# A change to a kernel

A Trainium2 kernel in Tile for eight cores. Each change is traced through the code before it is run; then its result is given, and at the end why.

## The inputs

From the reference program:

~~~python
kernel_name = 'mk_seq_postln_d1_jaxref_r4_fa5f1f'
~~~

The reference program's inputs, by name, type and shape, before any split over the cores:

~~~text
L0_attn_x: bfloat16 [8, 1024, 256]
L0_attn_Wq: bfloat16 [256, 256]
L0_attn_bq: bfloat16 [256]
L0_attn_Wdown: bfloat16 [256, 64]
L0_attn_bdown: bfloat16 [64]
L0_attn_Wup: bfloat16 [64, 512]
L0_attn_bup: bfloat16 [512]
L0_attn_Wout: bfloat16 [256, 256]
L0_attn_bout: bfloat16 [256]
L0_ffn_w_router: bfloat16 [256]
L0_ffn_W1: bfloat16 [256, 1024]
L0_ffn_b1: bfloat16 [1024]
L0_ffn_W2: bfloat16 [1024, 256]
L0_ffn_b2: bfloat16 [256]
~~~

## The kernel

This version passes the check below.

~~~python
import numpy as np
import concourse.bass as bass
import concourse.tile as tile
from concourse import mybir
from concourse.replica_groups import get_cc_xor_peer_info
F32 = mybir.dt.float32
BF16 = mybir.dt.bfloat16
ALU = mybir.AluOpType
ACTF = mybir.ActivationFunctionType
AX = mybir.AxisListType
ENG = mybir.EngineType
NB = 8
D = 256
H = 16
F = 1024
GROUPS = ((0, 1, 2, 3), (4, 5, 6, 7))
def input_shard_spec():
    return {"L0_attn_x": (None, ("core_a", "core_b", "hbm"), None)}
def kernel(tc, ins, outs):
    nc = tc.nc
    x = ins["L0_attn_x"]
    out = outs[0]
    from contextlib import ExitStack
    with ExitStack() as es:
        es.enter_context(tc.manual_schedule(engines={ENG.PE, ENG.Activation, ENG.DVE, ENG.Pool, ENG.SP}))
        const = es.enter_context(tc.tile_pool(name="const", bufs=1))
        work = es.enter_context(tc.tile_pool(name="work", bufs=2))
        keep = es.enter_context(tc.tile_pool(name="keep", bufs=1))
        small = es.enter_context(tc.tile_pool(name="small", bufs=4))
        ps = es.enter_context(tc.tile_pool(name="ps", bufs=1, space=bass.MemoryType.PSUM))
        x_sb = keep.tile([128, NB, D], BF16, name="x_sb")
        x1 = keep.tile([128, NB, D], BF16, name="x1")
        x1t = keep.tile([128, 2, NB * 128], BF16, name="x1t")
        score = keep.tile([128, NB], F32, name="score")
        sig = keep.tile([128, NB], F32, name="sig")
        wsel = keep.tile([128, NB], F32, name="wsel")
        srow = keep.tile([1, NB, 128], F32, name="srow")
        sgall = keep.tile([NB, 8, 128], F32, name="sgall")
        sgat = [sgall[b:b + 1] for b in range(NB)]
        zout = keep.tile([128, NB, D], BF16, name="zout")
        land = [keep.tile([128, 8, D], BF16, name=f"land{b}") for b in range(NB)]
        wdown = const.tile([128, 2, 64], BF16, name="wdown")
        wup = const.tile([64, 512], BF16, name="wup")
        wq = const.tile([128, 2, D], BF16, name="wq")
        wout = const.tile([128, 2, D], BF16, name="wout")
        rows = const.tile([1, 6, 512], BF16, name="rows")
        bdown = const.tile([64, 1], BF16, name="bdown")
        wr_b = const.tile([128, D], BF16, name="wr_b")
        wr_c = const.tile([128, 2], BF16, name="wr_c")
        w1 = const.tile([128, 2, F], BF16, name="w1")
        w2 = const.tile([128, 8, D], BF16, name="w2")
        b1c = const.tile([128, 8], BF16, name="b1c")
        nc.sync.dma_start(out=wdown[:], in_=ins["L0_attn_Wdown"][:, :].rearrange("(k p) c -> p k c", p=128))
        nc.scalar.dma_start(out=wup[:], in_=ins["L0_attn_Wup"][:, :])
        nc.sync.dma_start(out=x_sb[:, 0:1, :], in_=x[0:1, :, :].rearrange("b t d -> t b d"))
        nc.scalar.dma_start(out=wq[:], in_=ins["L0_attn_Wq"][:, :].rearrange("(k p) c -> p k c", p=128))
        nc.sync.dma_start(out=bdown[:], in_=ins["L0_attn_bdown"][:].unsqueeze(1))
        nc.sync.dma_start(out=rows[0:1, 1, :], in_=ins["L0_attn_bup"][:].unsqueeze(0))
        nc.sync.dma_start(out=rows[0:1, 0, 0:D], in_=ins["L0_attn_bq"][:].unsqueeze(0))
        warm = const.tile([128, 512], BF16, name="warm")
        nc.vector.memset(warm[:], 0.0)
        wact = const.tile([128, 1], F32, name="wact")
        nc.scalar.activation(out=wact[:], in_=warm[:, 0:1], func=ACTF.Exp)
        nc.sync.dma_start(out=x_sb[:, 1:8, :], in_=x[1:8, :, :].rearrange("b t d -> t b d"))
        nc.sync.dma_start(out=wout[:], in_=ins["L0_attn_Wout"][:, :].rearrange("(k p) c -> p k c", p=128))
        nc.sync.dma_start(out=wr_b[:], in_=ins["L0_ffn_w_router"][:].unsqueeze(0).to_broadcast([128, D]))
        nc.sync.dma_start(out=rows[0:1, 2, 0:D], in_=ins["L0_attn_bout"][:].unsqueeze(0))
        nc.sync.dma_start(out=wr_c[:], in_=ins["L0_ffn_w_router"][:].rearrange("(k p) -> p k", p=128),
                          allow_slow_non_contiguous=True)
        nc.sync.dma_start(out=w1[:], in_=ins["L0_ffn_W1"][:, :].rearrange("(k p) c -> p k c", p=128))
        nc.sync.dma_start(out=b1c[:], in_=ins["L0_ffn_b1"][:].rearrange("(k p) -> p k", p=128),
                          allow_slow_non_contiguous=True)
        nc.sync.dma_start(out=w2[:], in_=ins["L0_ffn_W2"][:, :].rearrange("(k p) c -> p k c", p=128))
        nc.sync.dma_start(out=rows[0:1, 3, 0:D], in_=ins["L0_ffn_b2"][:].unsqueeze(0))
        ident = const.tile([128, 128], BF16, name="ident")
        nc.gpsimd.memset(ident[:], 0.0)
        nc.gpsimd.affine_select(out=ident[:], in_=ident[:], pattern=[[-1, 128]], compare_op=ALU.not_equal,
                                fill=1.0, base=0, channel_multiplier=1)
        e0 = const.tile([128, 128], BF16, name="e0")
        nc.gpsimd.memset(e0[:], 0.0)
        nc.gpsimd.memset(e0[0:1, :], 1.0)
        bias_all = const.tile([128, 4, 192], BF16, name="bias_all")
        nc.gpsimd.memset(bias_all[:], 0.0)
        identf = const.tile([128, 128], F32, name="identf")
        mhalf = const.tile([128, 1], F32, name="mhalf")
        nc.gpsimd.memset(mhalf[:], -0.5)
        jst = const.tile([128, 32], BF16, name="jst")
        tall = const.tile([128, 1920], BF16, name="tall")
        tie = const.tile([128, 1024], BF16, name="tie")
        sw = const.tile([128, 1], F32, name="sw")
        wall = const.tile([128, 2, 4, 192], BF16, name="wall")
        wdt = const.tile([64, 2, 128], BF16, name="wdt")
        wox = const.tile([128, 2, 258], BF16, name="wox")
        wlo = const.tile([128, 2, 2], BF16, name="wlo")
        acc = const.tile([128, 2, 2], F32, name="acc")
        junk = const.tile([128, D], F32, name="junk")
        xw = const.tile([128, 2, 258], BF16, name="xw")
        boutx = const.tile([128, 258], BF16, name="boutx")
        boutlo = const.tile([128, 2], BF16, name="boutlo")
        bacc = const.tile([1, 2], F32, name="bacc")
        b2x = const.tile([128, D], BF16, name="b2x")
        b1f = const.tile([128, 8], F32, name="b1f")
        with nc.allow_low_precision("0/1 sums"):
            nc.vector.tensor_reduce(out=jst[:], in_=ident[:].rearrange("p (i m) -> p m i", i=4), axis=AX.X, op=ALU.add)
        tbank = ps.tile([128, 4, 2, 128], BF16, name="tbank", tag="t")
        turn = [0]
        def tps():
            turn[0] += 1
            return tbank[:, turn[0] % 4]
        T = [dict() for _ in range(NB)]
        warm_ps = ps.tile([128, 512], F32, name="warm_ps", tag="h", bufs=2)
        for _ in range(5):
            nc.tensor.matmul(warm_ps[:], warm[:, 0:128], warm[:], start=True, stop=True)
        def a1(b):
            t = T[b]
            xt_ps = tps()
            for k in range(2):
                nc.tensor.transpose(xt_ps[:, k, :], x_sb[:, b, 128 * k:128 * k + 128], ident[:])
            t["xt"] = xt = work.tile([128, 2, 128], BF16, name="xt", bufs=6)
            nc.scalar.copy(out=xt[:], in_=xt_ps)
        wdt_ps = tps()
        for k in range(2):
            nc.tensor.transpose(wdt_ps[0:64, k, :], wdown[:, k, :], ident[:])
        nc.vector.tensor_copy(out=wdt[:], in_=wdt_ps[0:64, :, :])
        a1(0)
        for k in range(2):
            nc.vector.tensor_copy(
                out=wall[:, k, :, 0:64].rearrange("p q (h d) -> p q h d", d=4),
                in_=wq[:, k, :].rearrange("p (h q d) -> p q h d", q=4, d=4))
        nc.vector.tensor_copy(out=bias_all[0:1, :, 0:64].rearrange("p q (h d) -> p q h d", d=4),
                              in_=rows[0:1, 0, 0:D].rearrange("p (h q d) -> p q h d", q=4, d=4))
        bps = ps.tile([128, 512], F32, name="bps", tag="y")
        for k in range(2):
            cps = ps.tile([128, 512], F32, name="cps", tag="h", bufs=2)
            nc.tensor.matmul(cps[:], wdt[:, k, :], wup[:], start=True, stop=True)
            src = cps[:].rearrange("p (g two d) -> p g two d", two=2, d=16)
            nc.vector.tensor_copy(
                out=wall[:, k, :, 64:128].rearrange("p q (g d) -> p q g d", d=4),
                in_=src[:, :, 0, :].rearrange("p g (q d) -> p q g d", d=4))
            nc.scalar.copy(
                out=wall[:, k, :, 128:192].rearrange("p q (g d) -> p q g d", d=16),
                in_=src[:, :, 1, :].rearrange("p (q g) d -> p q g d", g=4))
        nc.tensor.matmul(bps[0:1, :], bdown[:], wup[:], start=True, stop=False)
        nc.tensor.matmul(bps[0:1, :], e0[0:1, 0:1], rows[0:1, 1, :], start=False, stop=True)
        bsrc = bps[0:1, :].rearrange("p (g two d) -> p g two d", two=2, d=16)
        nc.vector.tensor_copy(out=bias_all[0:1, :, 64:128].rearrange("p q (g d) -> p q g d", d=4),
                              in_=bsrc[:, :, 0, :].rearrange("p g (q d) -> p q g d", d=4))
        nc.scalar.copy(out=bias_all[0:1, :, 128:192].rearrange("p q (g d) -> p q g d", d=16),
                       in_=bsrc[:, :, 1, :].rearrange("p (q g) d -> p q g d", g=4))
        def late_pool(step):
            if step == 0:
                nc.gpsimd.memset(xw[:], 0.0)
                for k in range(2):
                    nc.gpsimd.tensor_copy(out=xw[:, k, 128 * k:128 * k + 128], in_=ident[:])
                    nc.gpsimd.tensor_copy(out=xw[:, k, 256:257], in_=wr_c[:, k:k + 1])
                    nc.gpsimd.memset(xw[:, k, 257:258], 1.0)
            else:
                nc.gpsimd.memset(boutx[:], 0.0)
                nc.gpsimd.memset(boutlo[:], 0.0)
                for k in range(2):
                    nc.gpsimd.tensor_copy(out=wox[:, k, 0:256], in_=wout[:, k, :])
                nc.gpsimd.tensor_copy(out=boutx[0:1, 0:256], in_=rows[0:1, 2, 0:D])
                nc.gpsimd.tensor_copy(out=identf[:], in_=ident[:])
                nc.gpsimd.memset(b2x[:], 0.0)
                nc.gpsimd.tensor_copy(out=b2x[0:1, :], in_=rows[0:1, 3, 0:D])
                nc.gpsimd.tensor_copy(out=b1f[:], in_=b1c[:])
        def late_dve():
            for k in range(2):
                nc.vector.scalar_tensor_tensor(out=junk[:], in0=wout[:, k, :], scalar=1.0, in1=wr_b[:],
                                               op0=ALU.mult, op1=ALU.mult, accum_out=acc[:, k, 0:1])
                nc.vector.tensor_reduce(out=acc[:, k, 1:2], in_=wout[:, k, :], axis=AX.X, op=ALU.add)
            nc.vector.scalar_tensor_tensor(out=junk[0:1, :], in0=rows[0:1, 2, 0:D], scalar=1.0, in1=wr_b[0:1, :],
                                           op0=ALU.mult, op1=ALU.mult, accum_out=bacc[:, 0:1])
            nc.vector.tensor_copy(out=wox[:, :, 256:258], in_=acc[:])
            nc.vector.tensor_reduce(out=bacc[:, 1:2], in_=rows[0:1, 2, 0:D], axis=AX.X, op=ALU.add)
            nc.vector.tensor_tensor(out=wlo[:], in0=acc[:], in1=wox[:, :, 256:258], op=ALU.subtract)
            nc.vector.tensor_copy(out=boutx[0:1, 256:258], in_=bacc[:])
            nc.vector.tensor_reduce(out=sw[:], in_=wr_b[:], axis=AX.X, op=ALU.add)
            nc.vector.tensor_tensor(out=boutlo[0:1, :], in0=bacc[:], in1=boutx[0:1, 256:258], op=ALU.subtract)
        def tie_constant(step):
            if step == 0:
                nc.gpsimd.memset(tall[:], 0.0)
            elif step == 1:
                nc.gpsimd.affine_select(out=tall[:], in_=tall[:], pattern=[[1, 1920]], compare_op=ALU.is_ge,
                                        fill=-1e-30, base=-896, channel_multiplier=-1)
            else:
                pid = nc.gpsimd.partition_id()
                nc.gpsimd.tensor_copy(out=tie[:], in_=tall[:, bass.ds(896 - pid * 128, 1024)])
        cc = es.enter_context(tc.collective(
            replica_groups=[list(range(8))],
            shared_outs=[sgall[:]] + [t[:] for t in land], sems=16))
        GP = 14
        def a2(b, split=False):
            t = T[b]
            xt = t["xt"]
            qkv = ps.tile([128, 4, 256], F32, name="qkv", tag="qkv")
            t["qkvs"] = qkvs = work.tile([128, 3, 4, 64], BF16, name="qkvs", bufs=3)
            def evict(i0, i1, s0, s1):
                nc.scalar.copy(out=qkvs[:, s0:s1, i0:i1, :].rearrange("p s i c -> p i s c"),
                               in_=qkv[:, i0:i1, 64 * s0:64 * s1].rearrange("p i (s c) -> p i s c", s=s1 - s0))
            for half in range(2):
                for k in range(2):
                    for i in (2 * half, 2 * half + 1):
                        for q in range(4):
                            nc.tensor.matmul(qkv[32 * q:32 * q + 32, i, 0:192], xt[:, k, 32 * i:32 * i + 32],
                                             wall[:, k, q, :], start=(k == 0 and i % 2 == 0), stop=False,
                                             skip_group_check=True)
                for q in range(4):
                    nc.tensor.matmul(qkv[32 * q:32 * q + 32, 2 * half:2 * half + 2, 0:192], e0[:, 0:32],
                                     bias_all[:, q, :].unsqueeze(1).to_broadcast([128, 2, 192]),
                                     start=False, stop=True, skip_group_check=True)
                if split:
                    evict(2 * half, 2 * half + 2, 0, 2)
            if split:
                evict(0, 4, 2, 3)
            else:
                evict(0, 4, 0, 3)
        def a3(b):
            t = T[b]
            qkvs = t["qkvs"]
            t["v2"] = v2 = work.tile([128, 256, 2], BF16, name="v2", bufs=4)
            nc.gpsimd.tensor_copy(out=v2[:], in_=qkvs[:, 2].rearrange("p i c -> p (i c)").unsqueeze(2)
                                  .to_broadcast([128, 256, 2]))
        def b1_(b, split=False):
            t = T[b]
            qkvs = t["qkvs"]
            t["pqk"] = pqk = work.tile([128, 4, 16, 16, 4], BF16, name="pqk")
            q_ = qkvs[:, 0].rearrange("p i (h d) -> p i h d", d=4)
            k_ = qkvs[:, 1].rearrange("p i (g d) -> p i g d", d=4)
            if split:
                parts = ((nc.vector, 0, 2, 0, 16), (nc.vector, 2, 4, 0, 16))
            else:
                parts = ((nc.gpsimd, 0, 4, GP, 16), (nc.vector, 0, 4, 0, GP))
            for eng, i0, i1, g0, g1 in parts:
                n, m = g1 - g0, i1 - i0
                eng.tensor_tensor(
                    out=pqk[:, i0:i1, :, g0:g1, :],
                    in0=q_[:, i0:i1].unsqueeze(3).to_broadcast([128, m, 16, n, 4]),
                    in1=k_[:, i0:i1, g0:g1, :].unsqueeze(2).to_broadcast([128, m, 16, n, 4]), op=ALU.mult)
        def b2_(b):
            t = T[b]
            pqk = t["pqk"]
            t["s"] = s_ps = ps.tile([128, 2, 256], F32, name="s_ps", tag="s")
            pq = pqk[:].rearrange("p i h g d -> p i (h g) d")
            for j in range(4):
                for i in range(4):
                    nc.tensor.matmul(s_ps[32 * i:32 * i + 32, 0, :], jst[:], pq[:, i, :, j],
                                     start=(j == 0), stop=(j == 3), skip_group_check=True)
            for j in range(4):
                for q in range(4):
                    nc.tensor.matmul(s_ps[32 * q:32 * q + 32, 1, :].rearrange("p (i g h) -> p i h g", g=4, i=4), jst[:],
                                     pqk[:, :, :, 4 * q:4 * q + 4, j],
                                     start=(j == 0), stop=False, skip_group_check=True)
        def c1(b):
            t = T[b]
            t["nmax"] = nmax = small.tile([128, 16], BF16, name="nmax", bufs=3)
            nc.vector.tensor_reduce(out=nmax[:], in_=t["s"][:, 0, :].rearrange("p (h g) -> p h g", g=16),
                                    axis=AX.X, op=ALU.max, negate=True)
        def c2(b):
            t = T[b]
            s_ps = t["s"]
            for i in range(4):
                for q in range(4):
                    nc.tensor.matmul(
                        s_ps[32 * q:32 * q + 32, 1, 64 * i:64 * i + 64].rearrange("p (g h) -> p g h", g=4),
                        ident[:, 32 * i:32 * i + 32], t["nmax"][:].unsqueeze(1).to_broadcast([128, 4, 16]),
                        start=False, stop=True, skip_group_check=True)
            t["e"] = e = work.tile([128, 4, 4, 16], BF16, name="e", bufs=3)
            nc.scalar.activation(out=e[:].rearrange("p i g h -> p (i g h)"), in_=s_ps[:, 1, :], func=ACTF.Exp, scale=0.25)
        def d1(b):
            t = T[b]
            t["pa"] = pa = work.tile([128, 16, 16, 16], BF16, name="pa")
            ev = t["e"][:].rearrange("p i g h -> p (i g) h")
            vv = t["v2"][:]
            for eng, a0, a1_ in ((nc.gpsimd, GP, 16), (nc.vector, 0, GP)):
                n = a1_ - a0
                if n == 0:
                    continue
                eng.tensor_tensor(
                    out=pa[:, a0:a1_].rearrange("p a d h -> p (a d) h").rearrange("p a (h u) -> p a h u", u=2),
                    in0=ev[:, a0:a1_].unsqueeze(2).to_broadcast([128, n, 16, 16]),
                    in1=vv[:, 16 * a0:16 * a1_, :].unsqueeze(2).to_broadcast([128, 16 * n, 8, 2]), op=ALU.mult)
        def d2(b):
            t = T[b]
            t["o"] = o_ps = ps.tile([128, 272], F32, name="o_ps", tag="o")
            for j in range(4):
                for i in range(4):
                    nc.tensor.matmul(o_ps[32 * i:32 * i + 32, 256:272], jst[:], t["e"][:, i, j, :],
                                     start=(j == 0), stop=(j == 3), skip_group_check=True)
            for j in range(4):
                for i in range(4):
                    nc.tensor.matmul(o_ps[32 * i:32 * i + 32, 0:256], jst[:],
                                     t["pa"][:, 4 * i + j].rearrange("p d h -> p (d h)"),
                                     start=(j == 0), stop=(j == 3), skip_group_check=True)
        def e1(b):
            t = T[b]
            o_ps = t["o"]
            rs = small.tile([128, 16], F32, name="rs")
            nc.vector.reciprocal(out=rs[:], in_=o_ps[:, 256:272])
            t["on"] = on = work.tile([128, 256], BF16, name="on")
            nc.vector.tensor_tensor(out=on[:].rearrange("p (h d) -> p d h", d=16),
                                    in0=o_ps[:, 0:256].rearrange("p (d h) -> p d h", h=16),
                                    in1=rs[:].unsqueeze(1).to_broadcast([128, 16, 16]), op=ALU.mult)
        def e2(b):
            t = T[b]
            ot_ps = tps()
            for k in range(2):
                nc.tensor.transpose(ot_ps[:, k, :], t["on"][:, 128 * k:128 * k + 128], ident[:])
            t["ot"] = ot = work.tile([128, 2, 128], BF16, name="ot")
            nc.scalar.copy(out=ot[:], in_=ot_ps)
        def e3(b):
            t = T[b]
            ot = t["ot"]
            t["y"] = y = ps.tile([128, 512], F32, name="y", tag="y")
            nc.tensor.matmul(y[:, 0:258], e0[:], boutx[:], start=True, stop=False, skip_group_check=True)
            nc.tensor.matmul(y[:, 256:258], e0[:], boutlo[:], start=False, stop=False, skip_group_check=True)
            for k in range(2):
                nc.tensor.matmul(y[:, 0:258], t["xt"][:, k, :], xw[:, k, :], start=False, stop=False,
                                 skip_group_check=True)
            for k in range(2):
                nc.tensor.matmul(y[:, 0:258], ot[:, k, :], wox[:, k, :], start=False, stop=False,
                                 skip_group_check=True)
                nc.tensor.matmul(y[:, 256:258], ot[:, k, :], wlo[:, k, :], start=False, stop=(k == 1),
                                 skip_group_check=True)
        def f1(b):
            t = T[b]
            y = t["y"]
            t["nm"] = nm = small.tile([128, 1], F32, name="nm")
            nc.vector.tensor_scalar(out=nm[:], in0=y[:, 257:258], scalar1=-1.0 / D, scalar2=None, op0=ALU.mult)
            t["t1"] = t1 = small.tile([128, 1], F32, name="t1")
            nc.vector.scalar_tensor_tensor(out=t1[:], in0=nm[:], scalar=sw[:], in1=y[:, 256:257],
                                           op0=ALU.mult, op1=ALU.add)
            sq = work.tile([128, D], BF16, name="sq")
            t["var"] = var = small.tile([128, 1], F32, name="var")
            nc.scalar.activation(out=sq[:], in_=y[:, 0:D], func=ACTF.Square, bias=nm[:], accum_out=var[:])
        def f2(b):
            t = T[b]
            y = t["y"]
            rstd = small.tile([128, 1], F32, name="rstd")
            nc.gpsimd.tensor_scalar(out=rstd[:], in0=t["var"][:], scalar1=1.0 / D, scalar2=1e-5, op0=ALU.mult, op1=ALU.add)
            nc.gpsimd.tensor_tensor(out=rstd[:], in0=rstd[:], in1=mhalf[:], op=ALU.pow)
            nmr = small.tile([128, 1], F32, name="nmr")
            nc.gpsimd.tensor_tensor(out=nmr[:], in0=t["nm"][:], in1=rstd[:], op=ALU.mult)
            nc.gpsimd.tensor_tensor(out=score[:, b:b + 1], in0=t["t1"][:], in1=rstd[:], op=ALU.mult)
            nc.scalar.activation(out=x1[:, b, :], in_=y[:, 0:D], func=ACTF.Identity, bias=nmr[:], scale=rstd[:])
        def f3(b):
            sr_ps = T[b]["y"][0:1, 384:512]
            nc.tensor.matmul(sr_ps, score[:, b:b + 1], identf[:], start=True, stop=True, skip_group_check=True)
            nc.scalar.copy(out=srow[:, b, :], in_=sr_ps)
            cc.remote_dma_broadcast_einops(sgat[b], srow[:, b, :], remote_sem=cc.sems[b], repeat="R p f -> S p R f")
        def g1(b):
            xt1_ps = tps()
            for k in range(2):
                nc.tensor.transpose(xt1_ps[:, k, :], x1[:, b, 128 * k:128 * k + 128], ident[:])
            nc.scalar.copy(out=x1t[:, :, 128 * b:128 * b + 128], in_=xt1_ps)
            th = small.tile([128, 1], F32, name="th")
            nc.scalar.activation(out=th[:], in_=score[:, b:b + 1], func=ACTF.Tanh, scale=0.5)
            nc.gpsimd.tensor_scalar(out=sig[:, b:b + 1], in0=th[:], scalar1=0.25, scalar2=0.25, op0=ALU.mult, op1=ALU.add)
        def r0(b):
            t = T[b]
            cc.wait_inc(cc.sems[b], 16, acquire=[sgat[b]])
            t["sall"] = sall = work.tile([128, 1024], F32, name="sall", bufs=6)
            nc.sync.dma_start(out=sall[:], in_=sgat[b].rearrange("p r f -> p (r f)").unsqueeze(1).to_broadcast([1, 128, 1024]))
        def r1(b):
            t = T[b]
            cmpj = work.tile([128, 1024], BF16, name="cmpj")
            rank = small.tile([128, 1], F32, name="rank")
            nc.vector.scalar_tensor_tensor(out=cmpj[:], in0=t["sall"][:], scalar=score[:, b:b + 1], in1=tie[:],
                                           op0=ALU.subtract, op1=ALU.is_gt, accum_out=rank[:])
            nc.vector.scalar_tensor_tensor(out=wsel[:, b:b + 1], in0=rank[:], scalar=511.5, in1=sig[:, b:b + 1],
                                           op0=ALU.is_lt, op1=ALU.mult)
        HT = {}
        def w1_(group, fbs):
            n = 128 * len(group)
            c0 = 128 * group[0]
            if group not in HT:
                HT[group] = work.tile([128, 8, 512], BF16, name="ht", bufs=2)
            ht = HT[group]
            for fb in fbs:
                h_ps = ps.tile([128, 512], F32, name="h_ps", tag="h", bufs=2)
                for k in range(2):
                    nc.tensor.matmul(h_ps[:, 0:n], w1[:, k, 128 * fb:128 * fb + 128], x1t[:, k, c0:c0 + n],
                                     start=(k == 0), stop=(k == 1))
                nc.scalar.activation(out=ht[:, fb, 0:n], in_=h_ps[:, 0:n], func=ACTF.Gelu_apprx_tanh,
                                     bias=b1f[:, fb:fb + 1])
        def w2_(group, gi):
            b = group[gi]
            ht = HT[group]
            p = ps.tile([128, 512], F32, name="p", tag="h", bufs=2)
            nc.tensor.matmul(p[:, 0:D], e0[:], b2x[:], start=True, stop=False)
            for fb in range(8):
                nc.tensor.matmul(p[:, 0:D], ht[:, fb, 128 * gi:128 * gi + 128], w2[:, fb, :],
                                 start=False, stop=(fb == 7))
            T[b]["p"] = p
        def z1(b):
            t = T[b]
            t["z"] = z = work.tile([128, D], F32, name="z")
            zs = small.tile([128, 1], F32, name="zs")
            nc.vector.scalar_tensor_tensor(out=z[:], in0=t["p"][:, 0:D], scalar=wsel[:, b:b + 1], in1=x1[:, b, :],
                                           op0=ALU.mult, op1=ALU.add, accum_out=zs[:])
            t["nm2"] = nm = small.tile([128, 1], F32, name="nm2")
            nc.vector.tensor_scalar(out=nm[:], in0=zs[:], scalar1=-1.0 / D, scalar2=None, op0=ALU.mult)
            sq2 = work.tile([128, D], BF16, name="sq2")
            t["var2"] = var2 = small.tile([128, 1], F32, name="var2")
            nc.scalar.activation(out=sq2[:], in_=z[:], func=ACTF.Square, bias=nm[:], accum_out=var2[:])
        def z2(b):
            t = T[b]
            rstd2 = small.tile([128, 1], F32, name="rstd2")
            nc.gpsimd.tensor_scalar(out=rstd2[:], in0=t["var2"][:], scalar1=1.0 / D, scalar2=0.25e-5, op0=ALU.mult, op1=ALU.add)
            nc.gpsimd.tensor_tensor(out=rstd2[:], in0=rstd2[:], in1=mhalf[:], op=ALU.pow)
            nc.vector.tensor_scalar(out=zout[:, b, :], in0=t["z"][:], scalar1=t["nm2"][:], scalar2=rstd2[:],
                                    op0=ALU.add, op1=ALU.mult)
        def send(tiles):
            for arm in tc.SwitchCoreId([ENG.Pool, ENG.SP], n=128):
                rank = arm.logical % 8
                if rank == 0:
                    for b in tiles:
                        nc.sync.dma_start(out=out[b, 0:128, :], in_=zout[:, b, :])
                else:
                    info = get_cc_xor_peer_info(arm.logical, rank)
                    for b in tiles:
                        cc.remote_dma(land[b][:, rank, :], zout[:, b, :], remote_sem=cc.sems[8 + b],
                                      pid=info.peer_pid, routing_id=info.peer_routing_id,
                                      dma_engine_mask=info.peer_dma_mask)
        def recv(tiles):
            for arm in tc.SwitchCoreId([ENG.Pool, ENG.SP], n=128):
                rank = arm.logical % 8
                if rank == 0:
                    total = 0
                    for r in range(1, 8):
                        total += bin(get_cc_xor_peer_info(arm.logical + r, r).peer_dma_mask).count("1")
                    for b in tiles:
                        cc.wait_inc(cc.sems[8 + b], total, acquire=[land[b][:]])
                        nc.sync.dma_start(out=out[b, 128:1024, :].rearrange("(r p) d -> p r d", p=128),
                                          in_=land[b][:, 1:8, :])
        def ok(b):
            return 0 <= b < NB
        G0, G1 = GROUPS
        a2(0, split=True)
        a1(1)
        for t in range(NB):
            if ok(t - 2):
                d2(t - 2)
            if ok(t - 1):
                c2(t - 1)
            b1_(t, split=(t == 0))
            if t == 0:
                a3(0)
                late_pool(0)
            if ok(t - 2):
                e1(t - 2)
            if ok(t - 3):
                f2(t - 3)
            if ok(t + 1):
                a2(t + 1)
            b2_(t)
            if ok(t - 2):
                e2(t - 2)
            if ok(t + 2):
                a1(t + 2)
            if ok(t - 1):
                d1(t - 1)
            if ok(t + 1):
                a3(t + 1)
            if t == 0:
                late_pool(1)
            if t in (1, 2, 3):
                tie_constant(t - 1)
            if ok(t - 3):
                f3(t - 3)
                g1(t - 3)
            if t == 1:
                late_dve()
            if ok(t - 2):
                e3(t - 2)
            c1(t)
            if ok(t - 2):
                f1(t - 2)
            if ok(t - 5):
                r0(t - 5)
        d2(6)
        c2(7)
        e1(6)
        f2(5)
        w1_(G0, (0,))
        d1(7)
        e2(6)
        w1_(G0, (1,))
        f3(5)
        g1(5)
        e3(6)
        f1(6)
        w1_(G0, (2, 3))
        d2(7)
        r0(3)
        f2(6)
        e1(7)
        e2(7)
        w1_(G0, (4,))
        f3(6)
        g1(6)
        e3(7)
        f1(7)
        w1_(G0, (5, 6, 7))
        f2(7)
        r1(0)
        r0(4)
        f3(7)
        g1(7)
        w2_(G0, 0)
        z1(0)
        r1(1)
        r1(2)
        r0(5)
        z2(0)
        w2_(G0, 1)
        z1(1)
        r1(3)
        z2(1)
        w1_(G1, (0, 1))
        w2_(G0, 2)
        z1(2)
        z2(2)
        w1_(G1, (2, 3))
        w2_(G0, 3)
        z1(3)
        r0(6)
        z2(3)
        send((0, 1))
        w1_(G1, (4, 5))
        r1(4)
        r0(7)
        send((2, 3))
        w1_(G1, (6, 7))
        r1(5)
        recv((0, 1, 2, 3))
        w2_(G1, 0)
        r1(6)
        z1(4)
        w2_(G1, 1)
        r1(7)
        z2(4)
        z1(5)
        w2_(G1, 2)
        z2(5)
        z1(6)
        send((4, 5))
        w2_(G1, 3)
        z2(6)
        z1(7)
        send((6,))
        z2(7)
        send((7,))
        recv((4, 5, 6, 7))
~~~

## The check

Each version is built for the chip and then run in the instruction-level simulator with its race detector on. The run must end, and the outputs must be finite and agree with the reference within bounds. A version can fail by a data race, a semaphore race, a deadlock, NaN or inf, wrong values, a read of memory that it has not written, or a refusal by the build. The simulator fills memory that was never written with NaN and refuses most reads of bytes that still belong to an earlier tile. Tile gives a tile its slot at its first write; tiles of one tag take their slots in the order in which the code first writes them, while other ready work may be reordered; a deadlock over slots is found when the kernel is built. The race detector takes semaphore waits and drains, with what follows from them, as order. Queue order serves between TensorE's matmuls and transposes, except in the row-tile case below; on another engine it does not order a compute instruction's write after an earlier compute instruction's read, whatever the distance. It also counts as data races, when nothing orders them, two engines on one PSUM bank and 32-partition quadrant, reads included; two matmuls from different row tiles of one tiling mode into one bank and quadrant; and two Pool instructions in which different Q7 cores both read or both write the same 16 partitions, the cores being counted from each operand's start partition. A wait on an engine's compute instruction covers its earlier compute instructions. Most reads of SBUF or PSUM bytes last written under another tensor's name are refused, padding included.

## Change 1, to the kernel above

~~~diff
--- before.py
+++ after.py
@@ -377,7 +377,10 @@
                 HT[group] = work.tile([128, 8, 512], BF16, name="ht", bufs=2)
             ht = HT[group]
             for fb in fbs:
-                h_ps = ps.tile([128, 512], F32, name="h_ps", tag="h", bufs=2)
+                if group == G1 and fb % 3 == 2:
+                    h_ps = ps.tile([128, 512], F32, name="h_ps", tag="s")
+                else:
+                    h_ps = ps.tile([128, 512], F32, name="h_ps", tag="h", bufs=2)
                 for k in range(2):
                     nc.tensor.matmul(h_ps[:, 0:n], w1[:, k, 128 * fb:128 * fb + 128], x1t[:, k, c0:c0 + n],
                                      start=(k == 0), stop=(k == 1))
@@ -386,7 +389,9 @@
         def w2_(group, gi):
             b = group[gi]
             ht = HT[group]
-            p = ps.tile([128, 512], F32, name="p", tag="h", bufs=2)
+            if "pp" not in HT:
+                HT["pp"] = ps.tile([128, 4, 256], F32, name="pp", tag="qkv")
+            p = HT["pp"][:, (0, 2, 1, 3)[b % 4], :]
             nc.tensor.matmul(p[:, 0:D], e0[:], b2x[:], start=True, stop=False)
             for fb in range(8):
                 nc.tensor.matmul(p[:, 0:D], ht[:, fb, 128 * gi:128 * gi + 128], w2[:, fb, :],
@@ -447,6 +452,8 @@
             if t == 0:
                 a3(0)
                 late_pool(0)
+            if ok(t - 3):
+                f1(t - 3)
             if ok(t - 2):
                 e1(t - 2)
             if ok(t - 3):
@@ -474,12 +481,11 @@
             if ok(t - 2):
                 e3(t - 2)
             c1(t)
-            if ok(t - 2):
-                f1(t - 2)
             if ok(t - 5):
                 r0(t - 5)
         d2(6)
         c2(7)
+        f1(5)
         e1(6)
         f2(5)
         w1_(G0, (0,))
@@ -487,68 +493,70 @@
         e2(6)
         w1_(G0, (1,))
         f3(5)
-        g1(5)
         e3(6)
         f1(6)
-        w1_(G0, (2, 3))
+        r0(3)
+        r1(0)
+        f2(6)
         d2(7)
-        r0(3)
-        f2(6)
+        g1(5)
+        w1_(G0, (2,))
         e1(7)
         e2(7)
-        w1_(G0, (4,))
+        r1(1)
+        w1_(G0, (3,))
         f3(6)
         g1(6)
         e3(7)
         f1(7)
-        w1_(G0, (5, 6, 7))
+        w1_(G0, (4,))
+        r0(4)
         f2(7)
-        r1(0)
-        r0(4)
+        r1(2)
+        w1_(G0, (5,))
+        r1(3)
+        w1_(G0, (6,))
         f3(7)
         g1(7)
+        w1_(G0, (7,))
+        w1_(G1, (0,))
+        r0(5)
         w2_(G0, 0)
         z1(0)
-        r1(1)
-        r1(2)
-        r0(5)
+        r1(4)
+        w1_(G1, (1,))
+        w2_(G0, 1)
         z2(0)
-        w2_(G0, 1)
         z1(1)
-        r1(3)
+        w1_(G1, (2, 3))
+        r0(6)
+        w2_(G0, 2)
         z2(1)
-        w1_(G1, (0, 1))
-        w2_(G0, 2)
         z1(2)
+        r1(5)
+        w1_(G1, (4, 5))
+        w2_(G0, 3)
+        r0(7)
         z2(2)
-        w1_(G1, (2, 3))
-        w2_(G0, 3)
         z1(3)
-        r0(6)
+        w1_(G1, (6, 7))
+        r1(6)
         z2(3)
-        send((0, 1))
-        w1_(G1, (4, 5))
-        r1(4)
-        r0(7)
-        send((2, 3))
-        w1_(G1, (6, 7))
-        r1(5)
-        recv((0, 1, 2, 3))
         w2_(G1, 0)
-        r1(6)
+        send((0, 1, 2, 3))
         z1(4)
+        r1(7)
         w2_(G1, 1)
-        r1(7)
         z2(4)
         z1(5)
         w2_(G1, 2)
         z2(5)
         z1(6)
-        send((4, 5))
+        recv((0, 1, 2, 3))
         w2_(G1, 3)
         z2(6)
         z1(7)
-        send((6,))
+        send((4, 5, 6))
         z2(7)
         send((7,))
         recv((4, 5, 6, 7))
~~~

### Trace

1. The diff, hunk by hunk.
 - `w1_`: for `G1` and fb in {2, 5}, `h_ps` comes from PSUM tag "s" instead of "h".
 - `w2_`: `p` becomes a 256-column slice of one shared tile `pp`, tag "qkv", index `(0, 2, 1, 3)[b % 4]`.
 - Loop: `f1(t - 3)` is added before `e1`, and `f1(t - 2)` after `c1` is removed.
 - After the loop: `f1(5)` is added. `g1(5)`, the `r0`, `r1`, `w1_`, `z1` and `z2` calls are reordered. `send` is merged to (0,1,2,3) and (4,5,6), and the first `recv` moves after `z1(6)`.

2. PSUM space. Per partition, t = 4·2·128·2 = 2048 B, so 1 bank. h is 2 banks and y is 1. qkv = 4·256·4 = 4096 B, so 2. s is 1 and o (1088 B, padded) is 1. The total is 8 of 8. The new "s" tile is 512·4 = 2048 B, equal to `s_ps`. `pp` is 4096 B, equal to `qkv`. Nothing grows, and each tag keeps the default `bufs=1` its older users have.

3. Tag "s" lifetime. Does `h_ps` for fb 2 take the slot while `s_ps(7)` still has a user to come? The accessors of `s_ps(7)` are `b2_(7)`, `c1(7)` and `c2(7)` with its Exp. `c2(7)` is the second call after the loop, and the first `G1` use is `w1_(G1, (2, 3))`, much later. fb 5 follows fb 2's Gelu, traced in the same loop body. The slot release depends on those readers, so no engine waits for something behind itself. `group == G1` resolves because `G0, G1 = GROUPS` runs before any call.

4. Tag "qkv" lifetime. The last `qkv` tile is written in `a2(7)` at t = 6 and evicted there. `pp` is first written in `w2_(G0, 0)`. It is created once under the key "pp", which cannot equal a group tuple, and no later tile of the tag follows. So no release is demanded of it.

5. Banks inside `pp`. Index 0 and 1 lie in the first bank, 2 and 3 in the second. The b sequence 0..7 gives slices 0, 2, 1, 3, 0, 2, 1, 3, hence banks A, B, A, B, A, B, A, B. Each slice is 1024 B and stays inside one bank.

6. Does `start=True` of one block destroy another's sum? The Trainium skill on PSUM says `first_mm` clears the bits of the whole 2 KiB bank over the written quadrants, not the data. `w2_(G0, 2)` starts in bank A. The group for b = 0 closed with `stop=(fb == 7)` earlier in PE order, and its data remains. All nine matmuls of a `w2_` call are issued together, so two groups are never open in one bank. The first matmul of each has `start=True`, so stale bits from `qkv` do not matter, and the rest add in place.

7. Does TensorE write bank A while VectorE reads it? Reader and writer may touch different columns of one bank, which counts as a collision.
 - b = 2 writes bank A. The earlier reader is `z1(0)`, traced before `w2_(G0, 1)`.
 - b = 3 writes bank B. `z1(1)` is traced before `w1_(G1, (2, 3))`, so earlier.
 - b = 4 writes bank A again. Its readers `z1(0)` and `z1(2)` are both earlier.
 - b = 6 follows `z1(4)`, and b = 7 follows `z1(5)`.
 All of this is in one tensor, and the dependency tracker orders any pair of two engines on one bank of a tensor. `z1(b)` after its own `w2_` is a read after write on the same bytes. Adjacent blocks alternate banks, so `w2_(G0, 1)` can run beside `z1(0)` legally.

8. Operand form. `z1` takes `t["p"][:, 0:D]`, now a slice of a [128, 256] view, all of it written by the bias matmul under the name `pp`. VectorE has one PSUM tensor input there, while `x1` and `wsel` are in SBUF.

9. Moved `f1`. `y` has one slot. For b = 0, `e3(0)` writes at t = 2. At t = 3 the order is `f1(0)`, `e1(1)`, `f2(0)`, `f3(0)`, `e3(1)`. For b = 3 the same holds at t = 6. For b = 5, `e3(5)` is at t = 7, then come `f1(5)`, `f2(5)`, `f3(5)`, `e3(6)`. Then come `f1(6)`, `f2(6)`, `f3(6)`, `e3(7)`, `f1(7)`, `f2(7)`, `f3(7)`. Every user of y(b) precedes the first write of y(b+1), so no slot cycle exists. `nm`, `t1` and `var` are written before `f2` reads them. `sw` comes from `late_dve` at t = 1, before `f1(0)` at t = 3.

10. `g1(5)` moved after `d2(7)`. It uses `tps()`, which rotates slices of the single `tbank`. Each slice is filled and copied out within its call. `x1t` columns 512:1024 need `g1(4..7)`. `g1(7)` is traced before `w1_(G1, (0,))`, the first reader.

11. The `r0`/`r1` order. `r1(b)` needs `sall(b)`, `score` and `sig`.
 - `r1(0)` follows `r0(0)` (t = 5) and `g1(0)`.
 - `r1(3)` follows `r0(3)`, and `r1(4)` follows `r0(4)` and `g1(4)`.
 - `r1(5)` follows `r0(5)` and `g1(5)`, `r1(6)` follows `r0(6)`, and `r1(7)` follows `r0(7)`.
 `sall` has 6 slots: `r0(6)` needs `r1(0)` done, and `r0(7)` needs `r1(1)` done. Both are traced earlier. `z1(b)` always follows `r1(b)`; the closest case is `z1(7)`, after `r1(7)` two blocks before.

12. `z` and `sq2` have two slots. The order z1(0), z2(0), z1(1), z2(1), ..., z1(7), z2(7) keeps at most one live z. `ht` has two slots for two groups.

13. Could the cores block each other? `r0(b)` waits for 16 on `cc.sems[b]`, and each `f3(b)` precedes its `r0(b)` on every core: `f3(3)` at t = 6 before `r0(3)`, `f3(4)` at t = 7 before `r0(4)`, `f3(7)` before `r0(7)`. The early `r1(0)` holds VectorE only for `f3(0)` of all cores, issued at t = 3, which depends on no later work. That chain ends.

14. Sends. `send((0, 1, 2, 3))` follows `z2(3)`, `send((4, 5, 6))` follows `z2(6)`, and `send((7,))` follows `z2(7)`. Semaphore 8+b and `land[b]` are still used once per b, and `total` is unchanged. The first `recv` waits only for sends earlier in every peer's program. Merging puts four transfers in one arm where two stood. The internals of `remote_dma` are not printed, so any limit there is not judged.

15. Weighing. No certain fault and no possible one was found in the printed lines. The riskiest new access is the `start=True` matmul of `w2_(G0, 2)` into the bank that `z1(0)` reads. It is closed by `z1(0)` traced before it in one tensor. The forecast is that the version passes. The small remainder is for the group check on the shared tile and the larger send blocks.

Verdict before the run: it passes the check (chance of passing: 90 in 100).

### Result

The version passed the check.

## Why change 1 passed

A near version deadlocked:

~~~text
concourse.bass_interp.DeadlockException: Deadlock detected!
Tile y_1606 (needed by I-1607, InstMatmult from kernel.py::315) is waiting for a slot of tag 'y' (without tag= or offset=, a tile's tag is its name) of pool 'ps' (bufs=1); all of that tag's slots are held by y_1507.
If the tiles on a line above must be live at the same time, raise bufs= for their tag or give some of them another tag.
Core 0, ins I-1608, InstMatmult from kernel.py::316 deadlocked waiting for instruction I-1607, InstMatmult from kernel.py::315 to start in instruction I-1608
[cut]
~~~

From that version to this one:

~~~diff
--- before.py
+++ after.py
@@ -493,6 +493,6 @@
         e2(6)
         w1_(G0, (1,))
+        f3(5)
         e3(6)
-        f3(5)
         f1(6)
         r0(3)
~~~

The tightest place is PSUM tag "y" of pool `ps`, with one slot. Each tile y(b) is written by `e3(b)`, read by `f1` and `f2`, and used again in `f3(b)`: `sr_ps = T[b]["y"][0:1, 384:512]` takes a matmul and then `nc.scalar.copy`. The slot is freed only after all of these. `e3(b+1)` must therefore be traced after `f3(b)`, since the manual schedule keeps the TensorE order.

The change moves `f1` later in the loop and adds `f1(5)` after it. At the seam it still has `f1(5)`, `f2(5)`, `f3(5)`, then `e3(6)`.

The near version has `e3(6)` ahead of `f3(5)`. Its message says `y_1606`, needed by the matmul I-1607, waits for a slot of tag 'y' held by `y_1507`. The two versions differ only in the order of `e3(6)` and `f3(5)`, so these are y(6) and y(5). The matmul that y(5) still needs sits behind I-1607 on the same engine, so neither can go on. The rule comes from the message and from the code's `bufs=1`.

The new sharing of "qkv" by `pp` holds as well: one tensor holds all the slices.

On a chip. No chip run of this version is shown, and a pass in the simulator leaves that open.

The trace in hindsight. The forecast was right. Step 9 decided it: it lists `f1(5)`, `f2(5)`, `f3(5)`, `e3(6)` and concludes that every user of y(b) precedes the first write of y(b+1). That is the order the near version broke. Step 13 is false where it says "`r0(b)` waits for 16": `cc.wait_inc` only declares the count and holds no engine; the `sall` DMA that reads `sgat[b]` waits. The same holds for step 14's "The first `recv` waits": its output DMAs wait. Neither alters the conclusion. The result settles, for the checker, step 15's doubts on the group check over the shared tile and on the larger send blocks. Step 14 left the unprinted internals of `remote_dma` unjudged.

To carry over. When calls of a software pipeline are reordered around a PSUM tag with one slot, list every user of each tile, including late reuse of a spare column range as in `f3`, and check that the last one is traced before the next tile's first write.
